# A change to a kernel

A Trainium2 kernel in Tile for eight cores. Each change is traced through the code before it is run; then its result is given, and at the end why.

## The inputs

From the reference program:

~~~python
kernel_name = 'mk_adj_ffn_d2_adj_r2_a02c66'
~~~

The reference program's inputs, by name, type and shape, before any split over the cores:

~~~text
x: bfloat16 [128, 64, 128]
adj: bfloat16 [128, 64, 64]
L0_gnn_W: bfloat16 [128, 128]
L0_gnn_a: bfloat16 [256, 1]
L0_ffn_Wr: bfloat16 [128, 8]
L0_ffn_W1s: bfloat16 [128, 512]
L0_ffn_b1s: bfloat16 [512]
L0_ffn_W2s: bfloat16 [512, 128]
L0_ffn_b2s: bfloat16 [128]
L0_ffn_W1p: bfloat16 [8, 128, 512]
L0_ffn_b1p: bfloat16 [8, 512]
L0_ffn_W2p: bfloat16 [8, 512, 128]
L0_ffn_b2p: bfloat16 [8, 128]
L1_gnn_W_t: bfloat16 [128, 128]
L1_gnn_b_t: bfloat16 [128]
L1_gnn_W_h: bfloat16 [128, 128]
L1_gnn_theta: bfloat16 [128, 128]
L1_ffn_Wg: bfloat16 [128, 8]
L1_ffn_bg: bfloat16 [8]
L1_ffn_W1: bfloat16 [8, 128, 256]
L1_ffn_b1: bfloat16 [8, 256]
L1_ffn_W2: bfloat16 [8, 256, 128]
L1_ffn_b2: bfloat16 [8, 128]
~~~

## The kernel

This version passes the check below.

~~~python
from contextlib import ExitStack
from concourse import mybir
from concourse.masks import make_identity
BF = mybir.dt.bfloat16
F32 = mybir.dt.float32
ACT = mybir.ActivationFunctionType
ALU = mybir.AluOpType
AX = mybir.AxisListType
D = 128
GR = [(0, 2), (2, 3), (5, 3)]
TIE = 2.0 ** -20
def input_shard_spec():
    ax = ("core_a", "core_b", "hbm")
    return {"x": (ax, None, None), "adj": (ax, None, None)}
def kernel(tc, ins, outs):
    nc = tc.nc
    out = outs[0]
    with ExitStack() as es:
        cp = es.enter_context(tc.sbuf_pool(name="const", bufs=1))
        hp = es.enter_context(tc.sbuf_pool(name="hid", bufs=3))
        pu = es.enter_context(tc.psum_pool(name="pu", bufs=2))
        pd = es.enter_context(tc.psum_pool(name="pd", bufs=2))
        pm = es.enter_context(tc.psum_pool(name="pm", bufs=2))
        def cst(shape, dt, name):
            return cp.tile(shape, dt, name=name)
        def pmt(shape, dt):
            return pm.tile(shape, dt, name="mm")
        x_v = ins["x"].rearrange("(k b) t d -> (b t) k d", b=2)
        adj_v = ins["adj"].rearrange("(k b) i j -> (b i) k j", b=2)
        x_sb = cst([128, 8, D], BF, "x")
        adj_sb = cst([128, 8, 64], BF, "adj")
        W_sb = cst([128, D], BF, "W0")
        a_sb = cst([128, 2], BF, "a0")
        Wr_sb = cst([128, 8], BF, "Wr")
        b1raw = cst([52, 128], BF, "b1raw")
        b2cat = cst([9, D], BF, "b2cat")
        W1 = cst([128, 9, 512], BF, "W1")
        W2 = cst([128, 9, 4, D], BF, "W2")
        G3 = cst([128, 3, D], BF, "G3")
        bt = cst([1, D], BF, "bt")
        Wg_sb = cst([128, 8], BF, "Wg")
        bg = cst([1, 8], BF, "bg")
        b2r = cst([8, D], BF, "b2r")
        V1 = cst([128, 8, 256], BF, "V1")
        V2 = cst([128, 8, 2, D], BF, "V2")
        def ldx(g):
            k0, n = GR[g]
            nc.sync.dma_start(x_sb[:, k0:k0 + n, :], x_v[:, k0:k0 + n, :])
        ldx(0)
        nc.scalar.dma_start(adj_sb[:], adj_v)
        nc.sync.dma_start(W_sb[:], ins["L0_gnn_W"][:, :])
        nc.sync.dma_start(a_sb[:], ins["L0_gnn_a"].rearrange("(c f) o -> f (c o)", c=2))
        ldx(1)
        ldx(2)
        nc.sync.dma_start(b1raw[0:4, :], ins["L0_ffn_b1s"].rearrange("(c f) -> c f", c=4))
        nc.sync.dma_start(b1raw[4:36, :], ins["L0_ffn_b1p"].rearrange("e (c f) -> (e c) f", c=4))
        nc.sync.dma_start(b1raw[36:52, :], ins["L1_ffn_b1"].rearrange("e (c f) -> (e c) f", c=2))
        nc.sync.dma_start(Wr_sb[:], ins["L0_ffn_Wr"][:, :])
        nc.sync.dma_start(W1[:, 0, :], ins["L0_ffn_W1s"][:, :])
        nc.sync.dma_start(W2[:, 0, :, :], ins["L0_ffn_W2s"].rearrange("(c f) d -> f c d", c=4))
        nc.sync.dma_start(b2cat[0:8, :], ins["L0_ffn_b2p"][:, :])
        nc.sync.dma_start(b2cat[8:9, :], ins["L0_ffn_b2s"].rearrange("(o d) -> o d", o=1))
        for e in range(8):
            nc.sync.dma_start(W1[:, 1 + e, :], ins["L0_ffn_W1p"][e, :, :])
            nc.sync.dma_start(W2[:, 1 + e, :, :], ins["L0_ffn_W2p"][e, :, :].rearrange("(c f) d -> f c d", c=4))
        nc.sync.dma_start(G3[:, 0, :], ins["L1_gnn_theta"][:, :])
        nc.sync.dma_start(G3[:, 1, :], ins["L1_gnn_W_t"][:, :])
        nc.sync.dma_start(G3[:, 2, :], ins["L1_gnn_W_h"][:, :])
        nc.sync.dma_start(bt[:], ins["L1_gnn_b_t"].rearrange("(o d) -> o d", o=1))
        nc.sync.dma_start(Wg_sb[:], ins["L1_ffn_Wg"][:, :])
        nc.sync.dma_start(bg[:], ins["L1_ffn_bg"].rearrange("(o d) -> o d", o=1))
        nc.sync.dma_start(b2r[:], ins["L1_ffn_b2"][:, :])
        nc.sync.dma_start(V1[:], ins["L1_ffn_W1"].rearrange("e d f -> d e f"))
        nc.sync.dma_start(V2[:], ins["L1_ffn_W2"].rearrange("e (c f) d -> f e c d", c=2))
        nc.scalar.preload_act_table_set("natural_log_exp_and_others")
        ident = cst([128, 128], BF, "ident")
        make_identity(nc, ident[:])
        eps6 = cst([128, 1], F32, "eps6")
        nc.vector.memset(eps6[:], 1e-6)
        eps5 = cst([128, 1], F32, "eps5")
        nc.vector.memset(eps5[:], 1e-5)
        mhalf = cst([128, 8], F32, "mhalf")
        nc.vector.memset(mhalf[:], -0.5)
        ones1 = cst([1, 128], BF, "ones1")
        nc.vector.memset(ones1[:], 1.0)
        P_bd = cst([128, 8, 128], BF, "Pbd")
        nc.gpsimd.memset(P_bd[:], 0.0)
        A_bd = cst([128, 8, 128], BF, "Abd")
        nc.gpsimd.memset(A_bd[:], 0.0)
        tie = cst([128, 8], F32, "tie")
        nc.gpsimd.iota(tie[:], pattern=[[1, 8]], base=0, channel_multiplier=0, allow_small_or_imprecise_dtypes=True)
        nc.gpsimd.tensor_scalar(tie[:], tie[:], -TIE, None, op0=ALU.mult)
        mT = [cst([9, 8, 128], BF, f"mT{i}") for i in range(2)]
        nc.gpsimd.memset(mT[0][:], 1.0)
        WT_ps = pmt([128, 128], BF)
        nc.tensor.transpose(WT_ps[:], W_sb[:], ident[:])
        WT = cst([128, 128], BF, "WT")
        nc.vector.tensor_copy(WT[:], WT_ps[:])
        wa_ps = pmt([128, 2], F32)
        nc.tensor.matmul(wa_ps[:], lhsT=WT[:], rhs=a_sb[:], start=True, stop=True)
        wa = cst([128, 2, 64], BF, "wa")
        nc.vector.tensor_copy(wa[:], wa_ps[:].unsqueeze(2).to_broadcast([128, 2, 64]))
        ladj = cst([128, 8, 64], F32, "ladj")
        xn = {}
        xT = {}
        for i in "abcd":
            xn[i] = cst([128, 8, D], BF, f"xn{i}")
            xT[i] = cst([128, 8, 128], BF, f"xT{i}")
        stt = cst([128, 4, 8, 6], F32, "stats")
        mvt = cst([128, 4, 8, 2], F32, "mv")
        rst = cst([128, 4, 8], F32, "rstd")
        x1 = cst([128, 8, D], F32, "x1")
        x2 = cst([128, 8, D], F32, "x2")
        x2m = cst([128, 8, D], F32, "x2m")
        x3 = cst([128, 8, D], F32, "x3")
        x4 = cst([128, 8, D], F32, "x4")
        yo = cst([128, 8, D], BF, "yo")
        def layernorm(g, src, l, fast=False):
            k0, n = GR[g]
            s = slice(k0, k0 + n)
            li = "abcd".index(l)
            for k in range(k0, k0 + n):
                nc.vector.bn_stats(stt[:, li, k, :], src[:, k, :])
            for k in range(k0, k0 + n):
                nc.vector.bn_aggr(mvt[:, li, k, :], stt[:, li, k, :])
            rs = rst[:, li, s]
            if fast:
                nc.scalar.activation(rs, mvt[:, li, s, 1], ACT.Ln, bias=eps5[:])
                nc.scalar.activation(rs, rs, ACT.Exp, scale=-0.5)
            else:
                nc.vector.tensor_scalar(rs, mvt[:, li, s, 1], 1e-5, None, op0=ALU.add)
                nc.gpsimd.tensor_tensor(rs, rs, mhalf[:, 0:n], op=ALU.pow)
            for k in range(k0, k0 + n):
                eng = nc.vector if (fast and k % 2 == 0) else nc.gpsimd
                eng.tensor_scalar(xn[l][:, k, :], src[:, k, :], mvt[:, li, k, 0:1], rst[:, li, k:k + 1],
                                  op0=ALU.subtract, op1=ALU.mult)
            ps = pmt([128, n, 128], BF)
            for k in range(n):
                nc.tensor.transpose(ps[:, k, :], xn[l][:, k0 + k, :], ident[:])
            nc.vector.tensor_copy(xT[l][:, s, :], ps[:])
        e_t = cst([128, 8, 64], F32, "e")
        rl = cst([128, 8, 64], F32, "rl")
        mx = cst([128, 8], F32, "mx")
        sm = cst([128, 8], F32, "sm")
        wh = cst([128, 8, D], BF, "wh")
        pt = cst([128, 8, 128], BF, "pt")
        def gnn0(g):
            k0, n = GR[g]
            s = slice(k0, k0 + n)
            nc.scalar.activation(ladj[:, s, :], adj_sb[:, s, :], ACT.Ln, bias=eps6[:], scale=1.0)
            layernorm(g, x_sb, "a", fast=True)
            xt = xT["a"]
            z = pmt([128, n, 64], F32)
            nc.tensor.matmul(z[0:64, :, :], lhsT=wa[:, 1, :], rhs=xt[:, s, 0:64], start=True, stop=False, skip_group_check=True)
            nc.tensor.matmul(z[64:128, :, :], lhsT=wa[:, 1, :], rhs=xt[:, s, 64:128], start=True, stop=False, skip_group_check=True)
            for k in range(n):
                nc.tensor.matmul(z[:, k, :], lhsT=xt[:, k0 + k, :], rhs=wa[:, 0, :], start=False, stop=(k == n - 1), skip_group_check=True)
            wh_ps = pd.tile([128, n, D], F32, name="dn")
            for k in range(n):
                nc.tensor.matmul(wh_ps[:, k, :], lhsT=xt[:, k0 + k, :], rhs=W_sb[:], start=True, stop=True)
            e = e_t[:, s, :]
            nc.scalar.activation(rl[:, s, :], z[:], ACT.Relu, scale=0.8)
            nc.vector.scalar_tensor_tensor(e, z[:], 0.2, ladj[:, s, :], op0=ALU.mult, op1=ALU.add)
            nc.vector.tensor_tensor(e, e, rl[:, s, :], op=ALU.add)
            nc.vector.tensor_reduce(mx[:, s], e, axis=AX.X, op=ALU.max)
            nc.vector.tensor_tensor(e, e, mx[:, s].unsqueeze(2).to_broadcast([128, n, 64]), op=ALU.subtract)
            for b in range(2):
                q = slice(64 * b, 64 * b + 64)
                nc.scalar.activation(P_bd[q, s, q], e_t[q, s, :], ACT.Exp)
            nc.scalar.copy(wh[:, s, :], wh_ps[:])
            pt_ps = pmt([128, n, 128], BF)
            for k in range(n):
                nc.tensor.transpose(pt_ps[:, k, :], P_bd[:, k0 + k, :], ident[:])
            nc.vector.tensor_copy(pt[:, s, :], pt_ps[:])
            nc.vector.tensor_reduce(sm[:, s], P_bd[:, s, :], axis=AX.X, op=ALU.add)
            nc.vector.reciprocal(sm[:, s], sm[:, s])
            o_ps = pu.tile([128, n, D], F32, name="up")
            for k in range(n):
                nc.tensor.matmul(o_ps[:, k, :], lhsT=pt[:, k0 + k, :], rhs=wh[:, k0 + k, :], start=True, stop=True)
            for k in range(n):
                nc.vector.scalar_tensor_tensor(x1[:, k0 + k, :], o_ps[:, k, :], sm[:, k0 + k:k0 + k + 1], x_sb[:, k0 + k, :], op0=ALU.mult, op1=ALU.add)
        AT = cst([128, 8, 128], BF, "AT")
        def adjnorm():
            nrm = cst([128, 8], F32, "nrm")
            nc.vector.tensor_reduce(nrm[:], adj_sb[:], axis=AX.X, op=ALU.add)
            nc.vector.tensor_scalar(nrm[:], nrm[:], 1e-6, None, op0=ALU.add)
            nc.gpsimd.tensor_tensor(nrm[:], nrm[:], mhalf[:], op=ALU.pow)
            for k in range(8):
                for b in range(2):
                    q = slice(b * 64, b * 64 + 64)
                    nc.gpsimd.tensor_scalar(A_bd[q, k, q], adj_sb[q, k, :], nrm[q, k:k + 1], None, op0=ALU.mult)
            for h in range(2):
                ps = pmt([128, 4, 128], BF)
                for k in range(4):
                    nc.tensor.transpose(ps[:, k, :], A_bd[:, h * 4 + k, :], ident[:])
                nc.vector.tensor_tensor(AT[:, h * 4:h * 4 + 4, :], ps[:],
                                        nrm[:, h * 4:h * 4 + 4].unsqueeze(2).to_broadcast([128, 4, 128]), op=ALU.mult)
        lg = [cst([128, 8, 8], F32, f"lg{i}") for i in range(2)]
        m8 = [cst([128, 8, 8], F32, f"m8{i}") for i in range(2)]
        mk = [cst([128, 8, 8], F32, f"mk{i}") for i in range(2)]
        mkb = [cst([128, 8, 8], BF, f"mkb{i}") for i in range(2)]
        cc_t = cst([128, 8], F32, "cc")
        dd_t = cst([128, 8, 8], F32, "dd")
        def router(g, i, xt, Wsb, bias):
            k0, n = GR[g]
            s = slice(k0, k0 + n)
            ps = pmt([128, n, 8], F32)
            for k in range(n):
                nc.tensor.matmul(ps[:, k, :], lhsT=xt[:, k0 + k, :], rhs=Wsb[:], start=True, stop=True)
            l = lg[i][:, s, :]
            nc.vector.tensor_tensor(l, ps[:], bias[:].unsqueeze(1).to_broadcast([128, n, 8]), op=ALU.add)
            for k in range(k0, k0 + n):
                nc.vector.max(m8[i][:, k, :], lg[i][:, k, :])
            m = mk[i][:, s, :]
            m2 = m8[i][:, s, 1:2].to_broadcast([128, n, 8])
            nc.vector.tensor_tensor(m, l, m2, op=ALU.is_ge)
            if i == 0:
                nc.vector.tensor_tensor(cc_t[:, s], m8[i][:, s, 0], m8[i][:, s, 1], op=ALU.add)
                d = dd_t[:, s, :]
                nc.vector.scalar_tensor_tensor(d, cc_t[:, s].unsqueeze(2).to_broadcast([128, n, 8]), -0.5, l, op0=ALU.mult, op1=ALU.add)
                nc.scalar.activation(d, d, ACT.Tanh)
                nc.vector.tensor_scalar(d, d, 0.5, 0.5, op0=ALU.mult, op1=ALU.add)
                nc.vector.tensor_tensor(m, m, d, op=ALU.mult)
            nc.gpsimd.tensor_copy(mkb[i][:, s, :], m)
            t_ps = pmt([8, n, 128], BF)
            for k in range(n):
                nc.tensor.transpose(t_ps[:, k, :], mkb[i][:, k0 + k, :], ident[:])
            nc.vector.tensor_copy(mT[i][0:8, s, :], t_ps[:])
        def expert(gs, xt, w1, w2, b1col, nch, extra=None):
            k0 = GR[gs[0]][0]
            n = sum(GR[g][1] for g in gs)
            T = n * 128
            hT = hp.tile([128, nch, 640], BF, name=f"hT{nch}")
            xf = xt[:, k0:k0 + n, :].rearrange("p k t -> p (k t)")
            for c in range(nch):
                up = pu.tile([128, 640], F32, name="up")
                for t0 in range(0, T, 512):
                    t1 = min(T, t0 + 512)
                    nc.tensor.matmul(up[:, t0:t1], lhsT=w1[:, c * 128:(c + 1) * 128], rhs=xf[:, t0:t1], start=True, stop=True)
                nc.scalar.activation(hT[:, c, 0:T], up[:, 0:T], ACT.Gelu, bias=b1T[:, b1col + c:b1col + c + 1], scale=1.0)
            res = []
            for g in gs:
                g0, gn = GR[g]
                dn = pd.tile([128, gn, D], F32, name="dn")
                for k in range(gn):
                    kk = g0 - k0 + k
                    for c in range(nch):
                        nc.tensor.matmul(dn[:, k, :], lhsT=hT[:, c, kk * 128:(kk + 1) * 128], rhs=w2[:, c, :],
                                         start=(c == 0), stop=(c == nch - 1 and extra is None))
                    if extra is not None:
                        nc.tensor.matmul(dn[:, k, :], lhsT=extra[0][:, g0 + k, :], rhs=extra[1][:], start=False, stop=True)
                res.append((g, dn))
            return res
        def l0_step(gs, e):
            if e < 0:
                for g, dn in expert(gs, xT["b"], W1[:, 0, :], W2[:, 0, :, :], 0, 4, extra=(mT[0], b2cat)):
                    k0, n = GR[g]
                    nc.vector.tensor_tensor(x2[:, k0:k0 + n, :], dn[:], x1[:, k0:k0 + n, :], op=ALU.add)
                return
            for g, dn in expert(gs, xT["b"], W1[:, 1 + e, :], W2[:, 1 + e, :, :], 4 + 4 * e, 4):
                k0, n = GR[g]
                for k in range(n):
                    kk = k0 + k
                    nc.vector.scalar_tensor_tensor(x2[:, kk, :], dn[:, k, :], mk[0][:, kk, e:e + 1], x2[:, kk, :], op0=ALU.mult, op1=ALU.add)
        def l1_step(gs, e):
            for g, dn in expert(gs, xT["d"], V1[:, e, :], V2[:, e, :, :], 36 + 2 * e, 2):
                k0, n = GR[g]
                for k in range(n):
                    kk = k0 + k
                    dst = yo if e == 7 else x4
                    nc.vector.scalar_tensor_tensor(dst[:, kk, :], dn[:, k, :], mk[1][:, kk, e:e + 1], x4[:, kk, :], op0=ALU.mult, op1=ALU.add)
        f_t = cst([128, 8, D], BF, "f")
        th_t = cst([128, 8, D], F32, "th")
        o_t = cst([128, 8, D], F32, "o")
        mn_t = cst([128, 8, D], F32, "mn")
        pre_t = cst([128, 8, D], F32, "pre")
        def gnn1(g):
            k0, n = GR[g]
            s = slice(k0, k0 + n)
            nc.gpsimd.tensor_scalar(x2m[:, s, :], x2[:, s, :], -2.0, None, op0=ALU.add)
            layernorm(g, x2, "c")
            xt = xT["c"]
            f_ps = pmt([128, n, D], F32)
            for k in range(n):
                nc.tensor.matmul(f_ps[:, k, :], lhsT=xt[:, k0 + k, :], rhs=G3[:, 0, :], start=True, stop=True)
            nc.vector.tensor_copy(f_t[:, s, :], f_ps[:])
            t_ps = pmt([128, n, D], F32)
            for k in range(n):
                nc.tensor.matmul(t_ps[:, k, :], lhsT=xt[:, k0 + k, :], rhs=G3[:, 1, :], start=True, stop=False)
                nc.tensor.matmul(t_ps[:, k, :], lhsT=ones1[:], rhs=bt[:], start=False, stop=True)
            th = th_t[:, s, :]
            nc.scalar.activation(th, t_ps[:], ACT.Tanh, scale=0.5)
            d_ps = pmt([128, n, D], F32)
            for k in range(n):
                nc.tensor.matmul(d_ps[:, k, :], lhsT=AT[:, k0 + k, :], rhs=f_t[:, k0 + k, :], start=True, stop=False)
                nc.tensor.matmul(d_ps[:, k, :], lhsT=xt[:, k0 + k, :], rhs=nWh[:], start=False, stop=True)
            h_ps = pmt([128, n, D], F32)
            for k in range(n):
                nc.tensor.matmul(h_ps[:, k, :], lhsT=xt[:, k0 + k, :], rhs=G3[:, 2, :], start=True, stop=True)
            o = o_t[:, s, :]
            mn = mn_t[:, s, :]
            nc.vector.scalar_tensor_tensor(th, th, 1.0, d_ps[:], op0=ALU.add, op1=ALU.mult)
            nc.vector.scalar_tensor_tensor(o, th, 0.5, h_ps[:], op0=ALU.mult, op1=ALU.add)
            nc.vector.tensor_scalar(mn, o, 0.0, 0.5, op0=ALU.min, op1=ALU.mult)
            nc.scalar.activation(mn, mn, ACT.Tanh, scale=-1.0)
            nc.vector.scalar_tensor_tensor(pre_t[:, s, :], o, 0.0, x2m[:, s, :], op0=ALU.max, op1=ALU.add)
            nc.vector.tensor_scalar(mn, mn, 1.0, None, op0=ALU.add)
            nc.vector.reciprocal(mn, mn)
            nc.vector.scalar_tensor_tensor(x3[:, s, :], mn, 2.0, pre_t[:, s, :], op0=ALU.mult, op1=ALU.add)
        def pre1(g):
            k0, n = GR[g]
            s = slice(k0, k0 + n)
            layernorm(g, x3, "d")
            router(g, 1, xT["d"], Wg_sb, bgt)
            y_ps = pmt([128, n, D], F32)
            for k in range(n):
                nc.tensor.matmul(y_ps[:, k, :], lhsT=mT[1][0:8, k0 + k, :], rhs=b2r[:], start=True, stop=True)
            nc.vector.tensor_tensor(x4[:, s, :], y_ps[:], x3[:, s, :], op=ALU.add)
        out_v = out.rearrange("(r k b) t d -> (b t) r k d", r=8, b=2)
        def exchange(i, k0, n):
            every = cst([128, 8, n, D], BF, f"every{i}")
            ev = every[:].rearrange("p r k d -> p r (k d)")
            with tc.collective(replica_groups=[list(range(8))], shared_outs=[ev], sems=1) as cc:
                (recv,) = cc.sems
                inc = cc.remote_dma_broadcast_einops(ev, yo[:, k0:k0 + n, :].rearrange("p k d -> p (k d)"), remote_sem=recv, repeat="R p f -> S p R f")
                cc.wait_inc(recv, inc, acquire=[ev])
            for r in range(8):
                nc.sync.dma_start(out_v[:, r, k0:k0 + n, :], every[:, r, :, :])
        gnn0(0)
        layernorm(0, x1, "b")
        gnn0(1)
        b1T_ps = pmt([128, 52], BF)
        nc.tensor.transpose(b1T_ps[:], b1raw[:], ident[0:52, 0:52])
        b1T = cst([128, 52], F32, "b1T")
        nc.vector.tensor_copy(b1T[:], b1T_ps[:])
        gnn0(2)
        router(0, 0, xT["b"], Wr_sb, tie)
        l0_step([0], -1)
        layernorm(1, x1, "b")
        router(1, 0, xT["b"], Wr_sb, tie)
        l0_step([0], 0)
        l0_step([1], -1)
        l0_step([1], 0)
        layernorm(2, x1, "b")
        router(2, 0, xT["b"], Wr_sb, tie)
        nWh = cst([128, D], BF, "nWh")
        nc.gpsimd.tensor_scalar(nWh[:], G3[:, 2, :], -1.0, None, op0=ALU.mult)
        bg_ps = pmt([128, 8], F32)
        nc.tensor.matmul(bg_ps[:], lhsT=ones1[:], rhs=bg[:], start=True, stop=True)
        bgt = cst([128, 8], F32, "bgt")
        nc.vector.tensor_tensor(bgt[:], bg_ps[:], tie[:], op=ALU.add)
        adjnorm()
        for e in range(1, 8):
            l0_step([0, 1], e)
        gnn1(0)
        gnn1(1)
        pre1(0)
        pre1(1)
        for e in range(-1, 8):
            l0_step([2], e)
        gnn1(2)
        pre1(2)
        for e in range(8):
            l1_step([0, 1], e)
        exchange(0, 0, 5)
        for e in range(8):
            l1_step([2], e)
        exchange(1, 5, 3)
~~~

## The check

Each version is built for the chip and then run in the instruction-level simulator with its race detector on. The run must end, and the outputs must be finite and agree with the reference within bounds. A version can fail by a data race, a semaphore race, a deadlock, NaN or inf, wrong values, a read of memory that it has not written, or a refusal by the build. The simulator fills memory that was never written with NaN and refuses most reads of bytes that still belong to an earlier tile. Tile gives a tile its slot at its first write; tiles of one tag take their slots in the order in which the code first writes them, while other ready work may be reordered; a deadlock over slots is found when the kernel is built.

## Change 1, to the kernel above

~~~diff
--- before.py
+++ after.py
@@ -6,29 +6,62 @@
 ACT = mybir.ActivationFunctionType
 ALU = mybir.AluOpType
 AX = mybir.AxisListType
+ENG = mybir.EngineType
 D = 128
-GR = [(0, 2), (2, 3), (5, 3)]
+GR = [(0, 2), (2, 4), (6, 2)]
 TIE = 2.0 ** -20
 def input_shard_spec():
     ax = ("core_a", "core_b", "hbm")
     return {"x": (ax, None, None), "adj": (ax, None, None)}
+class Weaver:
+    def __init__(self):
+        self.flags = {}
+        self.now = 0.0
+    def set(self, flag, lat=0.0):
+        self.flags[flag] = self.now + lat
+    def run(self, streams):
+        st = [[t, i, g, None] for i, (t, g) in enumerate(streams)]
+        while st:
+            ready = []
+            for s in st:
+                if s[3] is None:
+                    ready.append((s[0], s[1], s))
+                elif s[3] in self.flags:
+                    ready.append((max(s[0], self.flags[s[3]]), s[1], s))
+            assert ready, [s[3] for s in st]
+            t, _, s = min(ready, key=lambda r: r[:2])
+            self.now = max(self.now, t)
+            s[3] = None
+            try:
+                y = next(s[2])
+            except StopIteration:
+                st.remove(s)
+                continue
+            if isinstance(y, str):
+                s[0], s[3] = t, y
+            else:
+                s[0] = t + y
 def kernel(tc, ins, outs):
     nc = tc.nc
     out = outs[0]
     with ExitStack() as es:
         cp = es.enter_context(tc.sbuf_pool(name="const", bufs=1))
         hp = es.enter_context(tc.sbuf_pool(name="hid", bufs=3))
+        tp = es.enter_context(tc.sbuf_pool(name="tmp", bufs=3))
         pu = es.enter_context(tc.psum_pool(name="pu", bufs=2))
         pd = es.enter_context(tc.psum_pool(name="pd", bufs=2))
         pm = es.enter_context(tc.psum_pool(name="pm", bufs=2))
+        es.enter_context(tc.manual_schedule(engines={ENG.PE, ENG.Activation, ENG.DVE, ENG.Pool, ENG.SP}))
         def cst(shape, dt, name):
             return cp.tile(shape, dt, name=name)
         def pmt(shape, dt):
             return pm.tile(shape, dt, name="mm")
         x_v = ins["x"].rearrange("(k b) t d -> (b t) k d", b=2)
         adj_v = ins["adj"].rearrange("(k b) i j -> (b i) k j", b=2)
+        adj_b = ins["adj"].rearrange("(k b) i j -> b i k j", b=2)
         x_sb = cst([128, 8, D], BF, "x")
         adj_sb = cst([128, 8, 64], BF, "adj")
+        A_bd = cst([128, 8, 128], BF, "Abd")
         W_sb = cst([128, D], BF, "W0")
         a_sb = cst([128, 2], BF, "a0")
         Wr_sb = cst([128, 8], BF, "Wr")
@@ -43,35 +76,40 @@
         b2r = cst([8, D], BF, "b2r")
         V1 = cst([128, 8, 256], BF, "V1")
         V2 = cst([128, 8, 2, D], BF, "V2")
-        def ldx(g):
-            k0, n = GR[g]
-            nc.sync.dma_start(x_sb[:, k0:k0 + n, :], x_v[:, k0:k0 + n, :])
-        ldx(0)
-        nc.scalar.dma_start(adj_sb[:], adj_v)
-        nc.sync.dma_start(W_sb[:], ins["L0_gnn_W"][:, :])
-        nc.sync.dma_start(a_sb[:], ins["L0_gnn_a"].rearrange("(c f) o -> f (c o)", c=2))
-        ldx(1)
-        ldx(2)
-        nc.sync.dma_start(b1raw[0:4, :], ins["L0_ffn_b1s"].rearrange("(c f) -> c f", c=4))
-        nc.sync.dma_start(b1raw[4:36, :], ins["L0_ffn_b1p"].rearrange("e (c f) -> (e c) f", c=4))
+        def ldx(eng, g):
+            k0, n = GR[g]
+            eng.dma_start(x_sb[:, k0:k0 + n, :], x_v[:, k0:k0 + n, :])
+        def lda(eng, g):
+            k0, n = GR[g]
+            eng.dma_start(adj_sb[:, k0:k0 + n, :], adj_v[:, k0:k0 + n, :])
+        ldx(nc.sync, 0)
+        nc.scalar.dma_start(W_sb[:], ins["L0_gnn_W"][:, :])
+        lda(nc.sync, 0)
+        nc.scalar.dma_start(a_sb[:], ins["L0_gnn_a"].rearrange("(c f) o -> f (c o)", c=2))
+        ldx(nc.sync, 1)
+        nc.sync.dma_start(adj_sb[:, 2:8, :], adj_v[:, 2:8, :])
+        nc.sync.dma_start(Wr_sb[:], ins["L0_ffn_Wr"][:, :])
+        nc.sync.dma_start(b1raw[0:32, :], ins["L0_ffn_b1p"].rearrange("e (c f) -> (e c) f", c=4))
+        nc.sync.dma_start(b1raw[32:36, :], ins["L0_ffn_b1s"].rearrange("(c f) -> c f", c=4))
         nc.sync.dma_start(b1raw[36:52, :], ins["L1_ffn_b1"].rearrange("e (c f) -> (e c) f", c=2))
-        nc.sync.dma_start(Wr_sb[:], ins["L0_ffn_Wr"][:, :])
-        nc.sync.dma_start(W1[:, 0, :], ins["L0_ffn_W1s"][:, :])
-        nc.sync.dma_start(W2[:, 0, :, :], ins["L0_ffn_W2s"].rearrange("(c f) d -> f c d", c=4))
+        def lde(e):
+            w1 = ins["L0_ffn_W1s"][:, :] if e == 8 else ins["L0_ffn_W1p"][e, :, :]
+            w2 = ins["L0_ffn_W2s"] if e == 8 else ins["L0_ffn_W2p"][e, :, :]
+            nc.sync.dma_start(W1[:, e, :], w1)
+            nc.sync.dma_start(W2[:, e, :, :], w2.rearrange("(c f) d -> f c d", c=4))
+        lde(0)
+        lde(1)
+        ldx(nc.sync, 2)
+        for e in range(2, 9):
+            lde(e)
         nc.sync.dma_start(b2cat[0:8, :], ins["L0_ffn_b2p"][:, :])
         nc.sync.dma_start(b2cat[8:9, :], ins["L0_ffn_b2s"].rearrange("(o d) -> o d", o=1))
-        for e in range(8):
-            nc.sync.dma_start(W1[:, 1 + e, :], ins["L0_ffn_W1p"][e, :, :])
-            nc.sync.dma_start(W2[:, 1 + e, :, :], ins["L0_ffn_W2p"][e, :, :].rearrange("(c f) d -> f c d", c=4))
-        nc.sync.dma_start(G3[:, 0, :], ins["L1_gnn_theta"][:, :])
-        nc.sync.dma_start(G3[:, 1, :], ins["L1_gnn_W_t"][:, :])
-        nc.sync.dma_start(G3[:, 2, :], ins["L1_gnn_W_h"][:, :])
+        for i, nm in enumerate(["theta", "W_t", "W_h"]):
+            nc.sync.dma_start(G3[:, i, :], ins["L1_gnn_" + nm][:, :])
         nc.sync.dma_start(bt[:], ins["L1_gnn_b_t"].rearrange("(o d) -> o d", o=1))
         nc.sync.dma_start(Wg_sb[:], ins["L1_ffn_Wg"][:, :])
         nc.sync.dma_start(bg[:], ins["L1_ffn_bg"].rearrange("(o d) -> o d", o=1))
         nc.sync.dma_start(b2r[:], ins["L1_ffn_b2"][:, :])
-        nc.sync.dma_start(V1[:], ins["L1_ffn_W1"].rearrange("e d f -> d e f"))
-        nc.sync.dma_start(V2[:], ins["L1_ffn_W2"].rearrange("e (c f) d -> f e c d", c=2))
         nc.scalar.preload_act_table_set("natural_log_exp_and_others")
         ident = cst([128, 128], BF, "ident")
         make_identity(nc, ident[:])
@@ -79,27 +117,24 @@
         nc.vector.memset(eps6[:], 1e-6)
         eps5 = cst([128, 1], F32, "eps5")
         nc.vector.memset(eps5[:], 1e-5)
-        mhalf = cst([128, 8], F32, "mhalf")
-        nc.vector.memset(mhalf[:], -0.5)
         ones1 = cst([1, 128], BF, "ones1")
         nc.vector.memset(ones1[:], 1.0)
+        onec = cst([128, 1], BF, "onec")
+        nc.vector.memset(onec[:], 1.0)
         P_bd = cst([128, 8, 128], BF, "Pbd")
-        nc.gpsimd.memset(P_bd[:], 0.0)
-        A_bd = cst([128, 8, 128], BF, "Abd")
-        nc.gpsimd.memset(A_bd[:], 0.0)
+        nc.vector.memset(P_bd[:], 0.0)
+        mhalf = cst([128, 8], F32, "mhalf")
+        nc.gpsimd.memset(mhalf[:], -0.5)
         tie = cst([128, 8], F32, "tie")
         nc.gpsimd.iota(tie[:], pattern=[[1, 8]], base=0, channel_multiplier=0, allow_small_or_imprecise_dtypes=True)
         nc.gpsimd.tensor_scalar(tie[:], tie[:], -TIE, None, op0=ALU.mult)
         mT = [cst([9, 8, 128], BF, f"mT{i}") for i in range(2)]
-        nc.gpsimd.memset(mT[0][:], 1.0)
-        WT_ps = pmt([128, 128], BF)
-        nc.tensor.transpose(WT_ps[:], W_sb[:], ident[:])
-        WT = cst([128, 128], BF, "WT")
-        nc.vector.tensor_copy(WT[:], WT_ps[:])
-        wa_ps = pmt([128, 2], F32)
-        nc.tensor.matmul(wa_ps[:], lhsT=WT[:], rhs=a_sb[:], start=True, stop=True)
+        W = Weaver()
+        b1T = cst([128, 52], F32, "b1T")
         wa = cst([128, 2, 64], BF, "wa")
-        nc.vector.tensor_copy(wa[:], wa_ps[:].unsqueeze(2).to_broadcast([128, 2, 64]))
+        nWh = cst([128, D], BF, "nWh")
+        bgt = cst([128, 8], F32, "bgt")
+        AT = cst([128, 8, 128], BF, "AT")
         ladj = cst([128, 8, 64], F32, "ladj")
         xn = {}
         xT = {}
@@ -115,86 +150,147 @@
         x3 = cst([128, 8, D], F32, "x3")
         x4 = cst([128, 8, D], F32, "x4")
         yo = cst([128, 8, D], BF, "yo")
+        def prep_wa():
+            WT_ps = pmt([128, 128], BF)
+            nc.tensor.transpose(WT_ps[:], W_sb[:], ident[:])
+            WT = cst([128, 128], BF, "WT")
+            nc.vector.tensor_copy(WT[:], WT_ps[:])
+            wa_ps = pmt([128, 2], F32)
+            nc.tensor.matmul(wa_ps[:], lhsT=WT[:], rhs=a_sb[:], start=True, stop=True)
+            nc.vector.tensor_copy(wa[:], wa_ps[:].unsqueeze(2).to_broadcast([128, 2, 64]))
+        def prep_b1():
+            b1T_ps = pmt([128, 52], BF)
+            nc.tensor.transpose(b1T_ps[:], b1raw[:], ident[0:52, 0:52])
+            nc.vector.tensor_copy(b1T[:], b1T_ps[:])
         def layernorm(g, src, l, fast=False):
             k0, n = GR[g]
             s = slice(k0, k0 + n)
             li = "abcd".index(l)
             for k in range(k0, k0 + n):
                 nc.vector.bn_stats(stt[:, li, k, :], src[:, k, :])
+                yield 0.2
             for k in range(k0, k0 + n):
                 nc.vector.bn_aggr(mvt[:, li, k, :], stt[:, li, k, :])
             rs = rst[:, li, s]
             if fast:
+                yield 0.2 + 0.08 * n
                 nc.scalar.activation(rs, mvt[:, li, s, 1], ACT.Ln, bias=eps5[:])
                 nc.scalar.activation(rs, rs, ACT.Exp, scale=-0.5)
+                yield 0.6
             else:
                 nc.vector.tensor_scalar(rs, mvt[:, li, s, 1], 1e-5, None, op0=ALU.add)
                 nc.gpsimd.tensor_tensor(rs, rs, mhalf[:, 0:n], op=ALU.pow)
+                yield 0.7 + 0.25 * n
             for k in range(k0, k0 + n):
-                eng = nc.vector if (fast and k % 2 == 0) else nc.gpsimd
+                eng = nc.vector if (g == 0 and fast and k % 2 == 0) else nc.gpsimd
                 eng.tensor_scalar(xn[l][:, k, :], src[:, k, :], mvt[:, li, k, 0:1], rst[:, li, k:k + 1],
                                   op0=ALU.subtract, op1=ALU.mult)
+            yield 0.4 if (g == 0 and fast) else 0.3 + 0.24 * n
             ps = pmt([128, n, 128], BF)
             for k in range(n):
                 nc.tensor.transpose(ps[:, k, :], xn[l][:, k0 + k, :], ident[:])
             nc.vector.tensor_copy(xT[l][:, s, :], ps[:])
+            yield 0.45 + 0.14 * n
         e_t = cst([128, 8, 64], F32, "e")
-        rl = cst([128, 8, 64], F32, "rl")
         mx = cst([128, 8], F32, "mx")
         sm = cst([128, 8], F32, "sm")
         wh = cst([128, 8, D], BF, "wh")
         pt = cst([128, 8, 128], BF, "pt")
+        def bc(v, n, m):
+            return v.unsqueeze(2).to_broadcast([128, n, m])
         def gnn0(g):
             k0, n = GR[g]
             s = slice(k0, k0 + n)
-            nc.scalar.activation(ladj[:, s, :], adj_sb[:, s, :], ACT.Ln, bias=eps6[:], scale=1.0)
-            layernorm(g, x_sb, "a", fast=True)
+            if g == 0:
+                prep_wa()
+            yield from layernorm(g, x_sb, "a", fast=g < 2)
+            if g < 2:
+                sl = s if g == 0 else slice(k0, 8)
+                nc.scalar.activation(ladj[:, sl, :], adj_sb[:, sl, :], ACT.Ln, bias=eps6[:], scale=1.0)
             xt = xT["a"]
             z = pmt([128, n, 64], F32)
             nc.tensor.matmul(z[0:64, :, :], lhsT=wa[:, 1, :], rhs=xt[:, s, 0:64], start=True, stop=False, skip_group_check=True)
             nc.tensor.matmul(z[64:128, :, :], lhsT=wa[:, 1, :], rhs=xt[:, s, 64:128], start=True, stop=False, skip_group_check=True)
             for k in range(n):
                 nc.tensor.matmul(z[:, k, :], lhsT=xt[:, k0 + k, :], rhs=wa[:, 0, :], start=False, stop=(k == n - 1), skip_group_check=True)
-            wh_ps = pd.tile([128, n, D], F32, name="dn")
+            wh_ps = pmt([128, n, D], F32)
             for k in range(n):
                 nc.tensor.matmul(wh_ps[:, k, :], lhsT=xt[:, k0 + k, :], rhs=W_sb[:], start=True, stop=True)
             e = e_t[:, s, :]
-            nc.scalar.activation(rl[:, s, :], z[:], ACT.Relu, scale=0.8)
-            nc.vector.scalar_tensor_tensor(e, z[:], 0.2, ladj[:, s, :], op0=ALU.mult, op1=ALU.add)
-            nc.vector.tensor_tensor(e, e, rl[:, s, :], op=ALU.add)
+            nc.vector.tensor_scalar(e, z[:], 0.2, None, op0=ALU.mult)
+            nc.vector.tensor_tensor(e, e, z[:], op=ALU.max)
+            nc.vector.tensor_tensor(e, e, ladj[:, s, :], op=ALU.add)
             nc.vector.tensor_reduce(mx[:, s], e, axis=AX.X, op=ALU.max)
-            nc.vector.tensor_tensor(e, e, mx[:, s].unsqueeze(2).to_broadcast([128, n, 64]), op=ALU.subtract)
-            for b in range(2):
-                q = slice(64 * b, 64 * b + 64)
-                nc.scalar.activation(P_bd[q, s, q], e_t[q, s, :], ACT.Exp)
-            nc.scalar.copy(wh[:, s, :], wh_ps[:])
+            nc.vector.tensor_tensor(e, e, bc(mx[:, s], n, 64), op=ALU.subtract)
+            if g == 0:
+                nc.scalar.copy(wh[:, s, :], wh_ps[:])
+            else:
+                nc.vector.tensor_copy(wh[:, s, :], wh_ps[:])
+            yield 0.5 + 0.4 * n
+            if g == 0:
+                for b in range(2):
+                    q = slice(64 * b, 64 * b + 64)
+                    nc.scalar.activation(P_bd[q, s, q], e_t[q, s, :], ACT.Exp)
+                yield 0.7
+            else:
+                nc.scalar.activation(e, e, ACT.Tanh, scale=-0.5)
+                yield 0.5
+                nc.gpsimd.tensor_scalar(e, e, 1.0, None, op0=ALU.add)
+                yield 0.6
+                nc.vector.reciprocal(e, e)
+                yield 0.5
+                for b in range(2):
+                    q = slice(64 * b, 64 * b + 64)
+                    nc.gpsimd.tensor_scalar(P_bd[q, s, q], e_t[q, s, :], 2.0, -1.0, op0=ALU.mult, op1=ALU.add)
+                yield 0.6
             pt_ps = pmt([128, n, 128], BF)
             for k in range(n):
                 nc.tensor.transpose(pt_ps[:, k, :], P_bd[:, k0 + k, :], ident[:])
             nc.vector.tensor_copy(pt[:, s, :], pt_ps[:])
-            nc.vector.tensor_reduce(sm[:, s], P_bd[:, s, :], axis=AX.X, op=ALU.add)
-            nc.vector.reciprocal(sm[:, s], sm[:, s])
-            o_ps = pu.tile([128, n, D], F32, name="up")
+            yield 0.45 + 0.14 * n
+            s_ps = pmt([128, n], F32)
+            for k in range(n):
+                nc.tensor.matmul(s_ps[:, k:k + 1], lhsT=pt[:, k0 + k, :], rhs=onec[:], start=True, stop=True)
+            o_ps = pmt([128, n, D], F32)
             for k in range(n):
                 nc.tensor.matmul(o_ps[:, k, :], lhsT=pt[:, k0 + k, :], rhs=wh[:, k0 + k, :], start=True, stop=True)
+            nc.vector.reciprocal(sm[:, s], s_ps[:])
             for k in range(n):
                 nc.vector.scalar_tensor_tensor(x1[:, k0 + k, :], o_ps[:, k, :], sm[:, k0 + k:k0 + k + 1], x_sb[:, k0 + k, :], op0=ALU.mult, op1=ALU.add)
-        AT = cst([128, 8, 128], BF, "AT")
+            yield 0.4 + 0.2 * n
+            if g == 0:
+                prep_b1()
+            yield from layernorm(g, x1, "b", fast=g == 0)
+            W.set(f"l0{g}")
+            yield from router(g, 0, xT["b"], Wr_sb, tie)
         def adjnorm():
+            yield "l00"
+            nc.gpsimd.memset(A_bd[0:64, :, 64:128], 0.0)
+            nc.gpsimd.memset(A_bd[64:128, :, 0:64], 0.0)
+            for b in range(2):
+                q = slice(b * 64, b * 64 + 64)
+                nc.sync.dma_start(A_bd[q, :, q], adj_b[b])
+            nc.gpsimd.memset(mT[0][:], 1.0)
+            nc.sync.dma_start(V1[:], ins["L1_ffn_W1"].rearrange("e d f -> d e f"))
+            nc.sync.dma_start(V2[:], ins["L1_ffn_W2"].rearrange("e (c f) d -> f e c d", c=2))
+            yield "l01"
+            yield 2.0
             nrm = cst([128, 8], F32, "nrm")
-            nc.vector.tensor_reduce(nrm[:], adj_sb[:], axis=AX.X, op=ALU.add)
+            nc.vector.tensor_reduce(nrm[:], A_bd[:], axis=AX.X, op=ALU.add)
             nc.vector.tensor_scalar(nrm[:], nrm[:], 1e-6, None, op0=ALU.add)
             nc.gpsimd.tensor_tensor(nrm[:], nrm[:], mhalf[:], op=ALU.pow)
-            for k in range(8):
-                for b in range(2):
-                    q = slice(b * 64, b * 64 + 64)
-                    nc.gpsimd.tensor_scalar(A_bd[q, k, q], adj_sb[q, k, :], nrm[q, k:k + 1], None, op0=ALU.mult)
+            nc.gpsimd.tensor_tensor(A_bd[:], A_bd[:], bc(nrm[:], 8, 128), op=ALU.mult)
+            nc.gpsimd.tensor_scalar(nWh[:], G3[:, 2, :], -1.0, None, op0=ALU.mult)
+            yield 7.0
             for h in range(2):
                 ps = pmt([128, 4, 128], BF)
                 for k in range(4):
                     nc.tensor.transpose(ps[:, k, :], A_bd[:, h * 4 + k, :], ident[:])
-                nc.vector.tensor_tensor(AT[:, h * 4:h * 4 + 4, :], ps[:],
-                                        nrm[:, h * 4:h * 4 + 4].unsqueeze(2).to_broadcast([128, 4, 128]), op=ALU.mult)
+                nc.vector.tensor_tensor(AT[:, h * 4:h * 4 + 4, :], ps[:], bc(nrm[:, h * 4:h * 4 + 4], 4, 128), op=ALU.mult)
+                yield 1.0
+            bg_ps = pmt([128, 8], F32)
+            nc.tensor.matmul(bg_ps[:], lhsT=ones1[:], rhs=bg[:], start=True, stop=True)
+            nc.vector.tensor_tensor(bgt[:], bg_ps[:], tie[:], op=ALU.add)
         lg = [cst([128, 8, 8], F32, f"lg{i}") for i in range(2)]
         m8 = [cst([128, 8, 8], F32, f"m8{i}") for i in range(2)]
         mk = [cst([128, 8, 8], F32, f"mk{i}") for i in range(2)]
@@ -209,66 +305,110 @@
                 nc.tensor.matmul(ps[:, k, :], lhsT=xt[:, k0 + k, :], rhs=Wsb[:], start=True, stop=True)
             l = lg[i][:, s, :]
             nc.vector.tensor_tensor(l, ps[:], bias[:].unsqueeze(1).to_broadcast([128, n, 8]), op=ALU.add)
+            yield 0.3
             for k in range(k0, k0 + n):
                 nc.vector.max(m8[i][:, k, :], lg[i][:, k, :])
             m = mk[i][:, s, :]
             m2 = m8[i][:, s, 1:2].to_broadcast([128, n, 8])
             nc.vector.tensor_tensor(m, l, m2, op=ALU.is_ge)
+            yield 0.2
             if i == 0:
                 nc.vector.tensor_tensor(cc_t[:, s], m8[i][:, s, 0], m8[i][:, s, 1], op=ALU.add)
                 d = dd_t[:, s, :]
-                nc.vector.scalar_tensor_tensor(d, cc_t[:, s].unsqueeze(2).to_broadcast([128, n, 8]), -0.5, l, op0=ALU.mult, op1=ALU.add)
+                nc.vector.scalar_tensor_tensor(d, bc(cc_t[:, s], n, 8), -0.5, l, op0=ALU.mult, op1=ALU.add)
+                yield 0.3
                 nc.scalar.activation(d, d, ACT.Tanh)
+                yield 0.3
                 nc.vector.tensor_scalar(d, d, 0.5, 0.5, op0=ALU.mult, op1=ALU.add)
                 nc.vector.tensor_tensor(m, m, d, op=ALU.mult)
+            W.set(f"mk{i}{g}")
             nc.gpsimd.tensor_copy(mkb[i][:, s, :], m)
+            yield 0.8
             t_ps = pmt([8, n, 128], BF)
             for k in range(n):
                 nc.tensor.transpose(t_ps[:, k, :], mkb[i][:, k0 + k, :], ident[:])
             nc.vector.tensor_copy(mT[i][0:8, s, :], t_ps[:])
-        def expert(gs, xt, w1, w2, b1col, nch, extra=None):
+            yield 0.4 + 0.14 * n
+            W.set(f"mT{i}{g}")
+        hts = {0: cst([128, 3, 4, 768], BF, "h0"), 1: cst([128, 3, 2, 768], BF, "h1")}
+        def combine(layer, g, e, dn):
+            k0, n = GR[g]
+            s = slice(k0, k0 + n)
+            if layer == 0 and e == 8:
+                nc.vector.tensor_tensor(x2[:, s, :], dn[:], x2[:, s, :], op=ALU.add)
+                W.set(f"x2{g}", 0.8)
+                return
+            if layer == 1 and e == 7:
+                for k in range(n):
+                    kk = k0 + k
+                    nc.vector.scalar_tensor_tensor(yo[:, kk, :], dn[:, k, :], mk[1][:, kk, e:e + 1], x4[:, kk, :], op0=ALU.mult, op1=ALU.add)
+                W.set(f"yo{g}", 0.8)
+                return
+            tmp = tp.tile([128, n, D], F32, name="tmp")
+            nc.vector.tensor_tensor(tmp[:], dn[:], bc(mk[layer][:, s, e], n, D), op=ALU.mult)
+            acc = x4 if layer else x2
+            src = x1 if layer == 0 and e == 0 else acc
+            nc.gpsimd.tensor_tensor(acc[:, s, :], src[:, s, :], tmp[:], op=ALU.add)
+        def downs(layer, gs, e, h, hi):
+            nch = 2 if layer else 4
+            w2 = V2[:, e, :, :] if layer else W2[:, e, :, :]
             k0 = GR[gs[0]][0]
-            n = sum(GR[g][1] for g in gs)
-            T = n * 128
-            hT = hp.tile([128, nch, 640], BF, name=f"hT{nch}")
-            xf = xt[:, k0:k0 + n, :].rearrange("p k t -> p (k t)")
-            for c in range(nch):
-                up = pu.tile([128, 640], F32, name="up")
-                for t0 in range(0, T, 512):
-                    t1 = min(T, t0 + 512)
-                    nc.tensor.matmul(up[:, t0:t1], lhsT=w1[:, c * 128:(c + 1) * 128], rhs=xf[:, t0:t1], start=True, stop=True)
-                nc.scalar.activation(hT[:, c, 0:T], up[:, 0:T], ACT.Gelu, bias=b1T[:, b1col + c:b1col + c + 1], scale=1.0)
-            res = []
             for g in gs:
                 g0, gn = GR[g]
                 dn = pd.tile([128, gn, D], F32, name="dn")
+                ex = layer == 0 and e == 8
                 for k in range(gn):
-                    kk = g0 - k0 + k
+                    t = slice((g0 - k0 + k) * 128, (g0 - k0 + k + 1) * 128)
                     for c in range(nch):
-                        nc.tensor.matmul(dn[:, k, :], lhsT=hT[:, c, kk * 128:(kk + 1) * 128], rhs=w2[:, c, :],
-                                         start=(c == 0), stop=(c == nch - 1 and extra is None))
-                    if extra is not None:
-                        nc.tensor.matmul(dn[:, k, :], lhsT=extra[0][:, g0 + k, :], rhs=extra[1][:], start=False, stop=True)
-                res.append((g, dn))
-            return res
-        def l0_step(gs, e):
-            if e < 0:
-                for g, dn in expert(gs, xT["b"], W1[:, 0, :], W2[:, 0, :, :], 0, 4, extra=(mT[0], b2cat)):
-                    k0, n = GR[g]
-                    nc.vector.tensor_tensor(x2[:, k0:k0 + n, :], dn[:], x1[:, k0:k0 + n, :], op=ALU.add)
-                return
-            for g, dn in expert(gs, xT["b"], W1[:, 1 + e, :], W2[:, 1 + e, :, :], 4 + 4 * e, 4):
-                k0, n = GR[g]
-                for k in range(n):
-                    kk = k0 + k
-                    nc.vector.scalar_tensor_tensor(x2[:, kk, :], dn[:, k, :], mk[0][:, kk, e:e + 1], x2[:, kk, :], op0=ALU.mult, op1=ALU.add)
-        def l1_step(gs, e):
-            for g, dn in expert(gs, xT["d"], V1[:, e, :], V2[:, e, :, :], 36 + 2 * e, 2):
-                k0, n = GR[g]
-                for k in range(n):
-                    kk = k0 + k
-                    dst = yo if e == 7 else x4
-                    nc.vector.scalar_tensor_tensor(dst[:, kk, :], dn[:, k, :], mk[1][:, kk, e:e + 1], x4[:, kk, :], op0=ALU.mult, op1=ALU.add)
+                        nc.tensor.matmul(dn[:, k, :], lhsT=h[:, hi, c, t], rhs=w2[:, c, :], start=(c == 0), stop=(c == nch - 1 and not ex))
+                        last = k == gn - 1 and c == nch - 1
+                        if c == nch - 1 and ex:
+                            nc.tensor.matmul(dn[:, k, :], lhsT=mT[0][:, g0 + k, :], rhs=b2cat[:], start=False, stop=True)
+                        if last:
+                            combine(layer, g, e, dn)
+                        yield
+            return
+        def main(steps):
+            pend = None
+            pn = 0
+            cnt = [0, 0]
+            for layer, gs, e, waits in steps:
+                for f in waits:
+                    if f not in W.flags and pend is not None:
+                        for _ in pend:
+                            pass
+                        pend = None
+                    yield f
+                nch = 2 if layer else 4
+                w1 = V1[:, e, :] if layer else W1[:, e, :]
+                b0 = 36 + 2 * e if layer else 4 * e
+                k0 = GR[gs[0]][0]
+                n = sum(GR[g][1] for g in gs)
+                T = n * 128
+                h = hts[layer]
+                hi = cnt[layer] % 3
+                cnt[layer] += 1
+                xf = xT["d" if layer else "b"][:, k0:k0 + n, :].rearrange("p k t -> p (k t)")
+                for c in range(nch):
+                    up = pu.tile([128, 1024], F32, name="up")
+                    for t0 in range(0, T, 512):
+                        t1 = min(T, t0 + 512)
+                        nc.tensor.matmul(up[:, t0:t1], lhsT=w1[:, c * 128:(c + 1) * 128], rhs=xf[:, t0:t1], start=True, stop=True)
+                    nc.scalar.activation(h[:, hi, c, 0:T], up[:, 0:T], ACT.Gelu, bias=b1T[:, b0 + c:b0 + c + 1], scale=1.0)
+                    if pend is not None:
+                        q = -(-pn // (nch - c)) if c < nch - 1 else pn
+                        for _ in range(q):
+                            next(pend, None)
+                        pn -= q
+                    yield 0.144 + T * 0.000833
+                if pend is not None:
+                    for _ in pend:
+                        pass
+                pend = downs(layer, gs, e, h, hi)
+                pn = n * nch
+                yield f"mk{layer}{gs[-1]}"
+            for _ in pend:
+                pass
         f_t = cst([128, 8, D], BF, "f")
         th_t = cst([128, 8, D], F32, "th")
         o_t = cst([128, 8, D], F32, "o")
@@ -277,41 +417,49 @@
         def gnn1(g):
             k0, n = GR[g]
             s = slice(k0, k0 + n)
+            yield f"x2{g}"
+            yield from layernorm(g, x2, "c")
             nc.gpsimd.tensor_scalar(x2m[:, s, :], x2[:, s, :], -2.0, None, op0=ALU.add)
-            layernorm(g, x2, "c")
             xt = xT["c"]
             f_ps = pmt([128, n, D], F32)
             for k in range(n):
                 nc.tensor.matmul(f_ps[:, k, :], lhsT=xt[:, k0 + k, :], rhs=G3[:, 0, :], start=True, stop=True)
             nc.vector.tensor_copy(f_t[:, s, :], f_ps[:])
+            yield 0.2
             t_ps = pmt([128, n, D], F32)
             for k in range(n):
                 nc.tensor.matmul(t_ps[:, k, :], lhsT=xt[:, k0 + k, :], rhs=G3[:, 1, :], start=True, stop=False)
                 nc.tensor.matmul(t_ps[:, k, :], lhsT=ones1[:], rhs=bt[:], start=False, stop=True)
             th = th_t[:, s, :]
             nc.scalar.activation(th, t_ps[:], ACT.Tanh, scale=0.5)
+            yield 0.5 + 0.2 * n
             d_ps = pmt([128, n, D], F32)
             for k in range(n):
                 nc.tensor.matmul(d_ps[:, k, :], lhsT=AT[:, k0 + k, :], rhs=f_t[:, k0 + k, :], start=True, stop=False)
                 nc.tensor.matmul(d_ps[:, k, :], lhsT=xt[:, k0 + k, :], rhs=nWh[:], start=False, stop=True)
+            th = th_t[:, s, :]
+            nc.vector.scalar_tensor_tensor(th, th, 1.0, d_ps[:], op0=ALU.add, op1=ALU.mult)
+            yield 0.3
             h_ps = pmt([128, n, D], F32)
             for k in range(n):
                 nc.tensor.matmul(h_ps[:, k, :], lhsT=xt[:, k0 + k, :], rhs=G3[:, 2, :], start=True, stop=True)
             o = o_t[:, s, :]
             mn = mn_t[:, s, :]
-            nc.vector.scalar_tensor_tensor(th, th, 1.0, d_ps[:], op0=ALU.add, op1=ALU.mult)
             nc.vector.scalar_tensor_tensor(o, th, 0.5, h_ps[:], op0=ALU.mult, op1=ALU.add)
+            yield 0.1
             nc.vector.tensor_scalar(mn, o, 0.0, 0.5, op0=ALU.min, op1=ALU.mult)
+            yield 0.3 + 0.35 * n
             nc.scalar.activation(mn, mn, ACT.Tanh, scale=-1.0)
             nc.vector.scalar_tensor_tensor(pre_t[:, s, :], o, 0.0, x2m[:, s, :], op0=ALU.max, op1=ALU.add)
+            yield 0.3 + 0.12 * n
             nc.vector.tensor_scalar(mn, mn, 1.0, None, op0=ALU.add)
             nc.vector.reciprocal(mn, mn)
+            yield 0.1
             nc.vector.scalar_tensor_tensor(x3[:, s, :], mn, 2.0, pre_t[:, s, :], op0=ALU.mult, op1=ALU.add)
-        def pre1(g):
-            k0, n = GR[g]
-            s = slice(k0, k0 + n)
-            layernorm(g, x3, "d")
-            router(g, 1, xT["d"], Wg_sb, bgt)
+            yield 0.3
+            yield from layernorm(g, x3, "d")
+            W.set(f"l1{g}")
+            yield from router(g, 1, xT["d"], Wg_sb, bgt)
             y_ps = pmt([128, n, D], F32)
             for k in range(n):
                 nc.tensor.matmul(y_ps[:, k, :], lhsT=mT[1][0:8, k0 + k, :], rhs=b2r[:], start=True, stop=True)
@@ -326,43 +474,23 @@
                 cc.wait_inc(recv, inc, acquire=[ev])
             for r in range(8):
                 nc.sync.dma_start(out_v[:, r, k0:k0 + n, :], every[:, r, :, :])
-        gnn0(0)
-        layernorm(0, x1, "b")
-        gnn0(1)
-        b1T_ps = pmt([128, 52], BF)
-        nc.tensor.transpose(b1T_ps[:], b1raw[:], ident[0:52, 0:52])
-        b1T = cst([128, 52], F32, "b1T")
-        nc.vector.tensor_copy(b1T[:], b1T_ps[:])
-        gnn0(2)
-        router(0, 0, xT["b"], Wr_sb, tie)
-        l0_step([0], -1)
-        layernorm(1, x1, "b")
-        router(1, 0, xT["b"], Wr_sb, tie)
-        l0_step([0], 0)
-        l0_step([1], -1)
-        l0_step([1], 0)
-        layernorm(2, x1, "b")
-        router(2, 0, xT["b"], Wr_sb, tie)
-        nWh = cst([128, D], BF, "nWh")
-        nc.gpsimd.tensor_scalar(nWh[:], G3[:, 2, :], -1.0, None, op0=ALU.mult)
-        bg_ps = pmt([128, 8], F32)
-        nc.tensor.matmul(bg_ps[:], lhsT=ones1[:], rhs=bg[:], start=True, stop=True)
-        bgt = cst([128, 8], F32, "bgt")
-        nc.vector.tensor_tensor(bgt[:], bg_ps[:], tie[:], op=ALU.add)
-        adjnorm()
-        for e in range(1, 8):
-            l0_step([0, 1], e)
-        gnn1(0)
-        gnn1(1)
-        pre1(0)
-        pre1(1)
-        for e in range(-1, 8):
-            l0_step([2], e)
-        gnn1(2)
-        pre1(2)
-        for e in range(8):
-            l1_step([0, 1], e)
-        exchange(0, 0, 5)
-        for e in range(8):
-            l1_step([2], e)
-        exchange(1, 5, 3)
+        def ex01():
+            yield "yo1"
+            exchange(0, 0, 6)
+        def ex2():
+            yield "yo2"
+            exchange(1, 6, 2)
+        def mainstream():
+            yield "l00"
+            steps = [(0, [0], e, []) for e in range(4)]
+            steps += [(0, [1], e, ["l01"] if e == 0 else []) for e in range(4)]
+            steps += [(0, [0, 1], e, []) for e in range(4, 8)]
+            steps += [(0, [0, 1], 8, ["mT00", "mT01"])]
+            steps += [(0, [2], e, ["l02"] if e == 0 else ["mT02"] if e == 8 else []) for e in range(9)]
+            steps += [(1, [0, 1], e, ["l10", "l11"] if e == 0 else []) for e in range(8)]
+            steps += [(1, [2], e, ["l12"] if e == 0 else []) for e in range(8)]
+            yield from main(steps)
+        W.run([
+            (0.0, gnn0(0)), (0.0, mainstream()), (0.5, gnn0(1)), (0.0, adjnorm()), (9.0, gnn0(2)),
+            (0.0, gnn1(0)), (0.0, gnn1(1)), (0.0, gnn1(2)), (0.0, ex01()), (0.0, ex2()),
+        ])
~~~

### Trace

**Step 1. Inventory, in the diff's order.**
- GR becomes (0,2),(2,4),(6,2). A `Weaver` class orders generators by estimated times and flags.
- Pool `tmp` (3 bufs) and `manual_schedule` over five engines are added. `adj_b` is a second view of adj, and `A_bd` is allocated earlier.
- DMA order changes. `b1raw`, `W1`, `W2` are re-indexed so the shared expert is 8. V1/V2 loads move into `adjnorm`.
- Constants: `onec` is added, the `P_bd` memset moves to Vector, `mhalf` to Pool. The `mT[0]` memset moves into `adjnorm`. `wa` and `b1T` are filled by prep functions.
- `layernorm`, `gnn0`, `router`, `gnn1` become generators. gnn0 changes leaky relu, exp (g>0), row sums, and moves `wh_ps`, `o_ps` to tag mm.
- `adjnorm` fills `A_bd` by DMA.
- Experts become `main`/`downs`/`combine`, with `hts` [128,3,nch,768] and `up` [128,1024].
- Exchanges become (0,6) and (6,2), started by flags yo1 and yo2.

**Step 2. PSUM space.** `up` is 1024·4 = 4096 bytes, two banks, times 2 = 4 banks. `dn` is at most 4·128·4 = 2048 bytes, times 2 = 2 banks. `mm` is at most 2048 bytes, times 2 = 2 banks. The total is 8 of 8 banks. Matmul pieces 0:512 and 512:768 each stay inside one bank. In SBUF, `hts` is 18432+9216, tmp 6144, every 12288+4096; the whole is near 160 KiB, well under about 208.

**Step 3. Loads and indices.** x arrives as 0:2, 2:6, 6:8; adj as 0:2 and 2:8. `b1raw` rows are 0:32 private, 32:36 shared, 36:52 layer 1. `b0 = 4*e` gives 32 for e=8, and layer 1 uses 36+2e. `lde(8)` takes W1s/W2s. `b2cat` row 8 is the shared bias, and `mT[0]` row 8 is 1.0. These all agree.

**Step 4. Slot deadlock under fixed order?** A cycle needs a third tile of a tag first written while an older one's reader is emitted later. In gnn0, z and wh_ps are both consumed before `yield 0.5 + 0.4 * n`; s_ps and o_ps both before `yield 0.4 + 0.2 * n`. Each router and gnn1 tile has its reader before the next yield: `f_ps` copy, `t_ps` Tanh, `d_ps` multiply, `h_ps` add. prep_wa and prep_b1 do not yield. `up` is followed at once by Gelu. In `downs`, `combine` is emitted after the last matmul of one dn and before the next dn is written; only one `pend` exists at a time. Every edge points back in emission order, so no slot cycle appears.

**Step 5. Can the Weaver's assertion fire?** mainstream waits l00, set by gnn0(0) without outside waits. l01 and l02 likewise. x20 and x21 come from the e=8 downs. x22 comes from the last [2] downs: at the wait for l10, if it is absent, `for _ in pend: pass` flushes and sets x22. If present, the next step drains pend. yo1 comes during step (1,[2],0), yo2 in the final loop. No flag is left unset.

**Step 6. Writes emitted before reads: mT[0].** The memset covers all nine rows and must precede the router copies. adjnorm resumes at l00. The g0 router reaches its copy 0.3+0.2+0.3+0.3+0.8 = 1.9 later. Later groups come after that, so no row is overwritten.

**Step 7. b1T, ladj, AT, nWh, bgt.** `prep_b1` runs before l00, hence before any Gelu. ladj for 2:8 is written by gnn0(1) near 0.5+4.2; gnn0(2) starts at 9.0. adjnorm finishes about 11 after l01. x20 follows 4 steps of 4·0.57, 4 steps of 4·0.784 and one more, over 20 after l01. These orders hold.

**Step 8. Is x4 read before it exists?** The flag `mk1g` is set before x4 is written, so this is the tight place. Let S be the start of the [2] layer-0 steps. Main needs 36·0.357 = 12.9. x21 is set near S+1.07+0.8, and gnn1(1) needs 4.77+4.78+4.77 = 14.3, so l11 is near S+16.2 and main waits for it. From l11: step 0 has two chunks of 0.784, ending at 1.567. Step 1 c=0 runs 6 of 12 downs, combining g0, whose x4 is long written. c=1 comes at 2.351 and combines g1. The g1 router emits mk at 0.5, the transposes at 1.3, and x4 at 1.3+0.96 = 2.26. 2.26 precedes 2.351, so the write is emitted first. If l02 delays S, the margin does not shrink, and if main arrives later than l11 it grows. For g2, l12 is near S+23.4 while its first combine follows S+28.7.

**Step 9. mk for two groups.** `yield f"mk{layer}{gs[-1]}"` awaits mk11 only; mk10 comes from a shorter stream with an earlier flag (l10 near S+11). Layer 0's mk00 was awaited by the first step. Nothing open.

**Step 10. Arithmetic.** max(0.2z, z) equals 0.2z+0.8relu(z). With T = tanh(-e/2), 1/(1+T) is (1+exp e)/2, and 2·that-1 is exp e. At e=0 it is 1; for very negative e it is about 0 with error near 1e-7, and T stays in [0,1), so no division by zero. Row sums by `pt`ᵀ·ones include the off-diagonal zeros. nrm over `A_bd` sums 64 entries plus zeros: the two memsets cover the off-diagonal halves and the two DMAs the rest, without overlap.

**Step 11. PSUM flags.** The Trainium skill's PSUM page says first_mm clears bits over bank × quadrants, not data. z starts on 0:64 and 64:128, disjoint quadrants, then accumulates. Each dn[:,k,:] group closes before the next starts, including the bias matmul. s_ps columns do not accumulate.

**Step 12. Operand legality.** Pool's new work reads SBUF only, among it tmp, acc, x1, e_t, A_bd and nrm, as the skill's PSUM page requires. `tensor_tensor(e, e, z[:])` has one PSUM input. PSUM outputs of transposes are even-length.

**Step 13. Rotating h.** hi runs 0,1,2; h[hi] is rewritten three steps later, after its downs were drained one step later. Each read covers 0:T, just written.

**Step 14. Exchanges.** yo1 follows yo0, so columns 0:6 are written. Sends precede waits alike on all cores, and each `every` tile is fresh. How the collective lowers under `manual_schedule` is not in the printed lines.

**Step 15. Weighing.** No fault was followed to a failure. The riskiest access is the layer-1 read of x4 for group 1, closed by the emission times 2.26 against 2.351 set by the yields around `nc.vector.tensor_tensor(x4[:, s, :], y_ps[:], x3[:, s, :], op=ALU.add)`. What remains is the unseen interplay of the collective with fixed order. The forecast is a pass.

Verdict before the run: it passes the check (chance of passing: 82 in 100).

### Result

The version passed the check.

## Why change 1 passed

A near version deadlocked:

~~~text
concourse.bass_interp.DeadlockException: Deadlock detected!
Tile mm_307 (needed by I-308, InstMatmult from kernel.py::249) is waiting for a slot of tag 'mm' (without tag= or offset=, a tile's tag is its name) of pool 'pm' (bufs=2); all of that tag's slots are held by mm_295, mm_302.
If the tiles on a line above must be live at the same time, raise bufs= for their tag or give some of them another tag.
Core 0, ins I-309, InstMatmult from kernel.py::249 deadlocked waiting for instruction I-308, InstMatmult from kernel.py::249 to start in instruction I-309
[cut]
~~~

From that version to this one (the hunks that bear on the fault; 3 others are left out):

~~~diff
--- before.py
+++ after.py
@@ -217,5 +217,4 @@
             for k in range(n):
                 nc.tensor.matmul(wh_ps[:, k, :], lhsT=xt[:, k0 + k, :], rhs=W_sb[:], start=True, stop=True)
-            yield 0.3 + 0.15 * n
             e = e_t[:, s, :]
             nc.vector.tensor_scalar(e, z[:], 0.2, None, op0=ALU.mult)
@@ -257,8 +256,7 @@
                 nc.tensor.matmul(o_ps[:, k, :], lhsT=pt[:, k0 + k, :], rhs=wh[:, k0 + k, :], start=True, stop=True)
             nc.vector.reciprocal(sm[:, s], s_ps[:])
-            yield 0.4
             for k in range(n):
                 nc.vector.scalar_tensor_tensor(x1[:, k0 + k, :], o_ps[:, k, :], sm[:, k0 + k:k0 + k + 1], x_sb[:, k0 + k, :], op0=ALU.mult, op1=ALU.add)
-                yield 0.26
+            yield 0.4 + 0.2 * n
             if g == 0:
                 prep_b1()
@@ -440,5 +438,7 @@
                 nc.tensor.matmul(d_ps[:, k, :], lhsT=AT[:, k0 + k, :], rhs=f_t[:, k0 + k, :], start=True, stop=False)
                 nc.tensor.matmul(d_ps[:, k, :], lhsT=xt[:, k0 + k, :], rhs=nWh[:], start=False, stop=True)
-            yield 0.5
+            th = th_t[:, s, :]
+            nc.vector.scalar_tensor_tensor(th, th, 1.0, d_ps[:], op0=ALU.add, op1=ALU.mult)
+            yield 0.3
             h_ps = pmt([128, n, D], F32)
             for k in range(n):
@@ -446,6 +446,4 @@
             o = o_t[:, s, :]
             mn = mn_t[:, s, :]
-            nc.vector.scalar_tensor_tensor(th, th, 1.0, d_ps[:], op0=ALU.add, op1=ALU.mult)
-            yield 0.1
             nc.vector.scalar_tensor_tensor(o, th, 0.5, h_ps[:], op0=ALU.mult, op1=ALU.add)
             yield 0.1
~~~

The likeliest breaking place is tag `mm`: `pm` has `bufs=2` and several generators interleave on it under `manual_schedule`. Deciding rule, from the message: a third tile waits while "all of that tag's slots are held". From the code: a stream that yields between writing a tile and emitting its reader lets another stream write the next one first.

In the near version `yield 0.3 + 0.15 * n` stood between the `wh_ps` matmuls and the readers of `z`. Counting its lines back from the hunk headers, line 249 is the `pt_ps` transpose. The ids fit if tiles and instructions share one counter (likely): `z` of group 1 (n=4) is mm_295 with 2+4 matmuls, `wh_ps` is mm_302 with 4, and group 0's `pt_ps` is mm_307, with I-308 and I-309 its n=2 transposes. The `z` readers would be emitted later, on DVE behind the `pt_ps` copy, which needs those transposes: a cycle.

Here `nc.vector.tensor_scalar(e, z[:], 0.2, None, op0=ALU.mult)` and the `wh_ps` copy precede `yield 0.5 + 0.4 * n`. The edits around `o_ps` and `d_ps` close the same opening; failure from those alone is not run. The earlier passing kernel had no `manual_schedule`, and `wh_ps` sat in tag `dn`.

On a chip. No chip run of this version is shown, and a pass in the simulator leaves that open.

The trace in hindsight. Step 4 decided it: it asked for slot cycles and found `z`, `wh_ps`, `s_ps`, `o_ps`, `d_ps` and `h_ps` each read before the next yield, which the near version lacked for all of these but `s_ps`, whose reciprocal already stood before `yield 0.4`. It left `pt_ps`, the tile that the message shows waiting, and the `layernorm` and `adjnorm` `mm` tiles unlisted; their copies also precede the next yield. Recounted: step 8's 14.3 is 4.77+4.78+4.77, with 2.26 against 2.351; step 6's 1.9 and step 2's eight banks hold. Step 15 ranked `x4` riskiest; the near run shows `mm` slots were at least as exposed. Step 14 left the collective's lowering under `manual_schedule` open, in unprinted lines; for the simulator, the pass settles that.

To carry over. When generators are woven under a manual schedule and share a two-slot PSUM tag, check for each tile that its last reader is emitted before the stream's next yield; two tiles held across one yield leave no slot for another stream.
